# Attention scores: separate query and key stacks with a zero-padded key stack, full-array score matmuls, constant rows carried through DRAM scratch, and the bias row sharing the probability buffer

A Trainium2 kernel in raw Bass, reviewed for correctness before it was run.

## The reference

~~~python
import numpy as np
import jax
import jax.numpy as jnp
def _softmax(x, axis=-1):
    return jax.nn.softmax(x, axis=axis)
def _gelu(x):
    return jax.nn.gelu(x, approximate=True)
def _silu(x):
    return jax.nn.silu(x)
def _sigmoid(x):
    return jax.nn.sigmoid(x)
def _layernorm(x, axis=-1, eps=1e-05):
    m = jnp.mean(x, axis=axis, keepdims=True)
    v = jnp.var(x, axis=axis, keepdims=True)
    return (x - m) / jnp.sqrt(v + eps)
def _scatter_add(tgt, idx, src, axis=0):
    return tgt.at[idx].add(src)
def _segment_sum(src, seg, n):
    return jax.ops.segment_sum(src, seg, n)
kernel_name = 'mk_hybrid_d1_jaxref_r8_825406'
def setup_inputs(seed: int=0):
    np.random.seed(seed)
    _w = jnp.asarray
    def _L0_attn_a_setup():
        import jax, jax.numpy as jnp
        import numpy as np
        NEG = -1000000000.0
        def _attention(x, Wq, bq, Wk, bk, Wv, bv, Wo, num_heads=16):
            B, N, E = x.shape
            H = num_heads
            D = E // H
            scale = D ** (-0.5)
            q = (jnp.einsum('bne,fe->bnf', x, Wq) + bq).reshape(B, N, H, D).transpose(0, 2, 1, 3)
            k = (jnp.einsum('bne,fe->bnf', x, Wk) + bk).reshape(B, N, H, D).transpose(0, 2, 1, 3)
            v = (jnp.einsum('bne,fe->bnf', x, Wv) + bv).reshape(B, N, H, D).transpose(0, 2, 1, 3)
            scores = jnp.einsum('bhqd,bhkd->bhqk', q, k) * scale
            scores = scores.at[:, :, 0, -1].set(NEG)
            scores = scores.at[:, :, -1, 0].set(NEG)
            weights = jax.nn.softmax(scores, axis=-1)
            out = jnp.einsum('bhqk,bhkd->bhqd', weights, v)
            out = out.transpose(0, 2, 1, 3).reshape(B, N, E)
            return jnp.einsum('bne,fe->bnf', out, Wo)
        key = jax.random.key(seed)
        ks = jax.random.split(key, 8)
        B, N, E = (4, 256, 128)
        s = E ** (-0.5)
        return {'x': jax.random.normal(ks[0], (B, N, E), jnp.float32), 'Wq': jax.random.normal(ks[1], (E, E), jnp.float32) * s, 'bq': jax.random.normal(ks[2], (E,), jnp.float32) * 0.02, 'Wk': jax.random.normal(ks[3], (E, E), jnp.float32) * s, 'bk': jax.random.normal(ks[4], (E,), jnp.float32) * 0.02, 'Wv': jax.random.normal(ks[5], (E, E), jnp.float32) * s, 'bv': jax.random.normal(ks[6], (E,), jnp.float32) * 0.02, 'Wo': jax.random.normal(ks[7], (E, E), jnp.float32) * s}
    _L0_attn_a_in = _L0_attn_a_setup()
    def _L0_attn_b_setup():
        import jax, jax.numpy as jnp
        import numpy as np
        N_FILTERS = 128
        N_HEADS = 16
        key = jax.random.key(seed)
        k1, k2, k3 = jax.random.split(key, 3)
        x = jax.random.normal(k1, (8, 128, N_FILTERS), dtype=jnp.float32)
        w_qkv = jax.random.normal(k2, (N_FILTERS, N_FILTERS * 3), dtype=jnp.float32) * (0.02 / N_FILTERS) ** 0.5
        w_out = jax.random.normal(k3, (N_FILTERS, N_FILTERS), dtype=jnp.float32) * (0.02 / N_FILTERS) ** 0.5
        return {'x': x, 'w_qkv': w_qkv, 'w_out': w_out}
    _L0_attn_b_in = _L0_attn_b_setup()
    def _L0_ffn_setup():
        import jax, jax.numpy as jnp
        import numpy as np
        TOP_K = 2
        key = jax.random.key(seed)
        ks = jax.random.split(key, 6)
        B, S, D, BN, E = (32, 256, 128, 64, 8)
        return {'x': jax.random.normal(ks[0], (B, S, D), dtype=jnp.float32), 'gate_w': jax.random.normal(ks[1], (E, D), dtype=jnp.float32) * 0.02, 'down_w': jax.random.normal(ks[2], (E, BN, D), dtype=jnp.float32) * 0.02, 'down_b': jax.random.normal(ks[3], (E, BN), dtype=jnp.float32) * 0.02, 'up_w': jax.random.normal(ks[4], (E, D, BN), dtype=jnp.float32) * 0.02, 'up_b': jax.random.normal(ks[5], (E, D), dtype=jnp.float32) * 0.02}
    _L0_ffn_in = _L0_ffn_setup()
    _d = {'L0_attn_a_x': _L0_attn_a_in['x'], 'L0_attn_a_Wq': _L0_attn_a_in['Wq'], 'L0_attn_a_bq': _L0_attn_a_in['bq'], 'L0_attn_a_Wk': _L0_attn_a_in['Wk'], 'L0_attn_a_bk': _L0_attn_a_in['bk'], 'L0_attn_a_Wv': _L0_attn_a_in['Wv'], 'L0_attn_a_bv': _L0_attn_a_in['bv'], 'L0_attn_a_Wo': _L0_attn_a_in['Wo'], 'L0_attn_b_w_qkv': _L0_attn_b_in['w_qkv'], 'L0_attn_b_w_out': _L0_attn_b_in['w_out'], 'L0_ffn_gate_w': _L0_ffn_in['gate_w'], 'L0_ffn_down_w': _L0_ffn_in['down_w'], 'L0_ffn_down_b': _L0_ffn_in['down_b'], 'L0_ffn_up_w': _L0_ffn_in['up_w'], 'L0_ffn_up_b': _L0_ffn_in['up_b']}
    _x0 = _d['L0_attn_a_x']
    _d['L0_attn_a_x'] = jax.random.normal(jax.random.fold_in(jax.random.key(seed), 1), (32, 256, 128), dtype=_x0.dtype)
    del _x0
    return _d
def reference(L0_attn_a_x, L0_attn_a_Wq, L0_attn_a_bq, L0_attn_a_Wk, L0_attn_a_bk, L0_attn_a_Wv, L0_attn_a_bv, L0_attn_a_Wo, L0_attn_b_w_qkv, L0_attn_b_w_out, L0_ffn_gate_w, L0_ffn_down_w, L0_ffn_down_b, L0_ffn_up_w, L0_ffn_up_b):
    def _L0_attn_a_ref(x, Wq, bq, Wk, bk, Wv, bv, Wo):
        import jax, jax.numpy as jnp
        import numpy as np
        NEG = -1000000000.0
        def _attention(x, Wq, bq, Wk, bk, Wv, bv, Wo, num_heads=16):
            B, N, E = x.shape
            H = num_heads
            D = E // H
            scale = D ** (-0.5)
            q = (jnp.einsum('bne,fe->bnf', x, Wq) + bq).reshape(B, N, H, D).transpose(0, 2, 1, 3)
            k = (jnp.einsum('bne,fe->bnf', x, Wk) + bk).reshape(B, N, H, D).transpose(0, 2, 1, 3)
            v = (jnp.einsum('bne,fe->bnf', x, Wv) + bv).reshape(B, N, H, D).transpose(0, 2, 1, 3)
            scores = jnp.einsum('bhqd,bhkd->bhqk', q, k) * scale
            scores = scores.at[:, :, 0, -1].set(NEG)
            scores = scores.at[:, :, -1, 0].set(NEG)
            weights = jax.nn.softmax(scores, axis=-1)
            out = jnp.einsum('bhqk,bhkd->bhqd', weights, v)
            out = out.transpose(0, 2, 1, 3).reshape(B, N, E)
            return jnp.einsum('bne,fe->bnf', out, Wo)
        return _attention(x, Wq, bq, Wk, bk, Wv, bv, Wo, num_heads=16)
    def _L0_attn_b_ref(x, w_qkv, w_out):
        import jax, jax.numpy as jnp
        import numpy as np
        N_FILTERS = 128
        N_HEADS = 16
        b, n, c = x.shape
        h = N_HEADS
        d = c // h
        qkv = jnp.einsum('bnc,ce->bne', x, w_qkv)
        q, k, v = jnp.split(qkv, 3, axis=-1)
        to_heads = lambda t: t.reshape(b, n, h, d).transpose(0, 2, 1, 3)
        q, k, v = (to_heads(q), to_heads(k), to_heads(v))
        scale = jnp.sqrt(jnp.asarray(c, jnp.float32))
        attn = jnp.einsum('bhnd,bhmd->bhnm', q, k) / scale
        attn = jax.nn.softmax(attn, axis=-1)
        out = jnp.einsum('bhnm,bhmd->bhnd', attn, v)
        out = out.transpose(0, 2, 1, 3).reshape(b, n, c)
        return jnp.einsum('bnc,co->bno', out, w_out)
    def _L0_ffn_ref(x, gate_w, down_w, down_b, up_w, up_b):
        import jax, jax.numpy as jnp
        import numpy as np
        TOP_K = 2
        pooled = x.mean(axis=1)
        gate = jax.nn.softmax(pooled @ gate_w.T, axis=-1)
        top_w, top_i = jax.lax.top_k(gate, TOP_K)
        top_w = top_w / (top_w.sum(axis=-1, keepdims=True) + 1e-08)
        Wd = down_w[top_i]
        bd = down_b[top_i]
        Wu = up_w[top_i]
        bu = up_b[top_i]
        h = jax.nn.gelu(jnp.einsum('bsd,bkcd->bksc', x, Wd) + bd[:, :, None, :], approximate=False)
        h = h * top_w[:, :, None, None]
        out = jnp.einsum('bksc,bkdc->bsd', h, Wu)
        out = out + (top_w[:, :, None] * bu).sum(axis=1)[:, None, :]
        return out
    x = L0_attn_a_x
    x = x + _L0_attn_a_ref(_layernorm(x, axis=-1), L0_attn_a_Wq, L0_attn_a_bq, L0_attn_a_Wk, L0_attn_a_bk, L0_attn_a_Wv, L0_attn_a_bv, L0_attn_a_Wo)
    x = x + _L0_ffn_ref(_layernorm(x, axis=-1), L0_ffn_gate_w, L0_ffn_down_w, L0_ffn_down_b, L0_ffn_up_w, L0_ffn_up_b)
    x = x + _L0_attn_b_ref(_layernorm(x, axis=-1), L0_attn_b_w_qkv, L0_attn_b_w_out)
    x = x + _L0_ffn_ref(_layernorm(x, axis=-1), L0_ffn_gate_w, L0_ffn_down_w, L0_ffn_down_b, L0_ffn_up_w, L0_ffn_up_b)
    return x
_drawn_inputs = setup_inputs
def setup_inputs(seed=0):
    import zlib
    import numpy as np
    out = dict(_drawn_inputs(seed))
    spreads = {}
    factors = {'L0_attn_a_bq': 8.0,
     'L0_attn_a_bk': 64.0,
     'L0_attn_b_w_qkv': 8.0,
     'L0_attn_b_w_out': 8.0,
     'L0_ffn_down_b': 23.333}
    for name, (base, spread) in spreads.items():
        noise = np.random.default_rng([zlib.crc32(name.encode()), seed]).standard_normal(out[name].shape)
        drawn = base * np.exp(spread * noise) if base else spread * noise
        out[name] = jnp.asarray(drawn.astype(out[name].dtype))
    for name, factor in factors.items():
        out[name] = (out[name] * factor).astype(out[name].dtype)
    return out
~~~

## The kernel before

This version passed the check below.

Parts that the change does not touch are left out, as marked.

~~~python
import numpy as np
import concourse.bass as bass
from concourse import mybir
from contextlib import ExitStack
FP32 = mybir.dt.float32
BF16 = mybir.dt.bfloat16
U32 = mybir.dt.uint32
ALU = mybir.AluOpType
ACT = mybir.ActivationFunctionType
AX = mybir.AxisListType
P = 128
ITEMS, TOKENS, WIDTH = 32, 256, 128
TILES = TOKENS // P
HEADS, HEAD = 16, 8
PAIRS = HEADS // 2
EXPERTS, HIDDEN, TOP = 8, 64, 2
EPS = 1e-5
NEG = -1.0e30
Q_PARTS = (0, 0, 0, 1, 1, 2)
K_PARTS = (0, 1, 2, 0, 1, 0)
SLOTS = len(Q_PARTS)
BLOCK = 64
MASK_ROW = SLOTS * HEAD
MAX_ROW = MASK_ROW + 2
SCORE_ROWS = MAX_ROW
RING = 4
GROUPS, PER_GROUP = 4, 4
def rows_of_constants():
    tail = np.zeros((2, BLOCK - MASK_ROW, 2, TOKENS), np.float32)
    tail[0, 0, 0, 0] = NEG
    tail[0, 1, 0, TOKENS - 1] = NEG
    tail[:, 0, 1, TOKENS - 1] = 1.0
    tail[:, 1, 1, 0] = 1.0
    tail[:, 2:5, 1, :] = 1.0
    return tail
def build(nc, x_in, attn_w, attn_b, gate_w, down_w, down_b, up_w, up_b, tail_c, ident_c, iota_c, out):
    ctx = ExitStack()
    with ctx:
        def sb(name, shape, dt=FP32):
            return ctx.enter_context(nc.sbuf_tensor(name, shape, dt))
        def sem(name):
            return ctx.enter_context(nc.semaphore(name))
        x = sb("x", [P, ITEMS * TILES, WIDTH])
        normT = sb("normT", [P, ITEMS, TOKENS])
        pooled = sb("pooled", [P, ITEMS])
        stack = [sb(f"stack{r}", [P, 2, PAIRS, TOKENS], BF16) for r in range(RING)]
        values = [sb(f"values{r}", [P, TILES, HEADS, 32]) for r in range(RING)]
        qk32 = [sb(f"qk32_{i}", [P, 2, TOKENS]) for i in range(2)]
        rest = [sb(f"rest{i}", [P, 2, TOKENS]) for i in range(2)]
        parts = [sb(f"parts{i}", [P, 3, 2, TOKENS], BF16) for i in range(2)]
        probs = [sb(f"probs{i}", [P, PER_GROUP, TILES, TOKENS]) for i in range(2)]
        xn = [sb(f"xn{i}", [P, TILES, WIDTH]) for i in range(2)]
        yn = [sb(f"yn{i}", [P, TILES, WIDTH]) for i in range(2)]
        xnT = [sb(f"xnT{i}", [P, TOKENS]) for i in range(2)]
        raw = [sb(f"raw{i}", [P, TILES, 6]) for i in range(4)]
        mv = [sb(f"mv{i}", [P, TILES, 2]) for i in range(4)]
        varp = [sb(f"varp{i}", [P, TILES]) for i in range(4)]
        rstd = [sb(f"rstd{i}", [P, TILES]) for i in range(4)]
        nmax = [sb(f"nmax{i}", [P, TILES, HEADS]) for i in range(2)]
        mrest = [sb(f"mrest{i}", [P, TILES * HEADS]) for i in range(2)]
        mparts = [sb(f"mparts{i}", [P, TILES * 2, 3, PAIRS], BF16) for i in range(2)]
        maxT = [sb(f"maxT{i}", [2 * 3 * PAIRS, TOKENS], BF16) for i in range(2)]
        oT = [sb(f"oT{i}", [P, GROUPS, TOKENS]) for i in range(2)]
        rsum = sb("rsum", [P, TILES, HEADS])
        o = sb("o", [P, TILES, WIDTH])
        onT = sb("onT", [P, TOKENS])
        wa = sb("wa", [P, 4 * WIDTH + 3])
        wb = sb("wb", [P, 4 * WIDTH])
        bqs = sb("bqs", [P, 1])
# ... lines 70 to 88 left out
        tsum = sb("tsum", [ITEMS, 1])
        wt = sb("wt", [ITEMS, TOP])
        wide = sb("wide", [ITEMS, TOP, HIDDEN])
        hot = sb("hot", [ITEMS, TOP, EXPERTS])
        mix = sb("mix", [ITEMS, EXPERTS])
        weight = sb("weight", [P, ITEMS])
        hotT = sb("hotT", [EXPERTS, TOP + 1, ITEMS])
        biasd = sb("biasd", [P, ITEMS])
        biasu = sb("biasu", [ITEMS, WIDTH])
        biasrow = sb("biasrow", [1, ITEMS * WIDTH])
        index = sb("index", [1, ITEMS * TOP], U32)
        wd = [sb(f"wd{i}", [P, TOP, HIDDEN]) for i in range(2)]
        wu = [sb(f"wu{i}", [P, WIDTH]) for i in range(2)]
        hT = [sb(f"hT{i}", [P, TOKENS]) for i in range(2)]
        scratch = [nc.dram_tensor(f"scratch{i}", [2 * SLOTS, P, TOKENS], BF16, kind="Internal").ap() for i in range(2)]
        banks = [ctx.enter_context(nc.psum_tensor(f"bank{i}", [P, 512], FP32)) for i in range(8)]
        s_bank, t_bank, o_bank, m_bank = banks[0:2], banks[2:4], banks[4:6], banks[6:8]
        x_dram = x_in.rearrange("b (t p) d -> p (b t) d", p=P)
        out_dram = out.rearrange("b (t p) d -> p (b t) d", p=P)
        apart = {}
        def wait_apart(engine, signal, value):
            if not isinstance(value, int):
                if engine.engine not in apart:
                    apart[engine.engine] = engine.alloc_register("apart")
                register = apart[engine.engine]
# ... lines 114 to 116 left out
            engine.wait_ge(signal, value)
        consts_in = sem("consts_in")
        x_in_sem = sem("x_in_sem")
        set_up = sem("set_up")
        with nc.Block() as block:
            @block.sync
            def _(sp):
                for i in range(4):
                    n = ITEMS * TILES // 4
                    sp.dma_start(x[:, i * n:(i + 1) * n, :], x_dram[:, i * n:(i + 1) * n, :]).then_inc(x_in_sem, 16)
                sp.wait_ge(x_in_sem, 64)
            @block.scalar
            def _(act):
# ... lines 130 to 132 left out
                loads += [(up_sb[HIDDEN * k:HIDDEN * (k + 1), :, :], up_w[:, :, :]) for k in range(TOP)]
                for dst, src in loads:
                    act.dma_start(dst, src).then_inc(consts_in, 16)
                act.wait_ge(consts_in, 16 * len(loads))
                nc.scalar.mul(bqs[:, :], wa[:, 512:513], float(HEAD) ** -0.5)
                nc.scalar.copy(identb[:, :], ident[:, :])
            @block.gpsimd
            def _(pool):
                nc.gpsimd.memset(minus_half[:, :], -0.5)
                nc.gpsimd.memset(ones[:, :], 1.0)
                for r in range(RING):
                    nc.gpsimd.memset(values[r][:, :, :, HEAD + 1:], 0.0)
                    nc.gpsimd.memset(values[r][:, :, :, HEAD:HEAD + 1], 1.0)
        def attention(name, w, bias, scale, masked):
            BACK, AHEAD, LOOP0 = 2, 5, 4
            ROUNDS = (ITEMS - AHEAD - LOOP0) // RING
            LOOP1 = LOOP0 + ROUNDS * RING
            def s(what):
                return sem(f"{name}_{what}")
            raw_done, mv_done = s("raw_done"), s("mv_done")
            var_done, rstd_done, xn_ready = s("var_done"), s("rstd_done"), s("xn_ready")
            xT_done, xnT_ready = s("xT_done"), s("xnT_ready")
            qk_done, qk32_ready, hi_ready = s("qk_done"), s("qk32_ready"), s("hi_ready")
            v_done, v_ready = s("v_done"), s("v_ready")
            rest_done, mid_done, parts_ready = s("rest_done"), s("mid_done"), s("parts_ready")
            bounced = [s(f"bounced{i}") for i in range(2)]
            stack_in = [s(f"stack_in{i}") for i in range(2)]
            tail_in = s("tail_in")
            s_done, max_done = s("s_done"), s("max_done")
            mhi_done, mrest_done, mmid_done, mparts_ready = s("mhi_done"), s("mrest_done"), s("mmid_done"), s("mparts_ready")
            mT_done, maxT_ready = s("mT_done"), s("maxT_ready")
            max_in = [s(f"max_in{i}") for i in range(2)]
            t_done, exp_done = s("t_done"), s("exp_done")
            pv_done, oT_ready = s("pv_done"), s("oT_ready")
            on_done = [s(f"on_done{t}") for t in range(TILES)]
            rsum_done, o_ready = s("rsum_done"), s("o_ready")
            oT2_done, onT_ready = s("oT2_done"), s("onT_ready")
            wo_done, x_ready = s("wo_done"), s("x_ready")
            raw2, mv2, var2, rstd2, yn_ready = s("raw2"), s("mv2"), s("var2"), s("rstd2"), s("yn_ready")
            yT_done, yT_ready = s("yT_done"), s("yT_ready")
            wq, wk, wv, wo = (w[:, i * WIDTH:(i + 1) * WIDTH] for i in range(4))
            def steps(engine, emit):
                def peeled(n):
                    emit(n, n % RING, lambda k: 0 <= n + k < ITEMS, lambda k: (n + k) // 2)
                for n in range(-AHEAD, LOOP0):
                    peeled(n)
                with engine.Fori(0, ROUNDS) as i:
                    for u in range(RING):
                        emit(i * RING + (LOOP0 + u), (LOOP0 + u) % RING, lambda k: True,
                             lambda k: i * (RING // 2) + (LOOP0 + u + k) // 2)
                for n in range(LOOP1, ITEMS + BACK):
                    peeled(n)
            def tiles_of(item):
                return bass.ds(item * TILES, TILES)
            def tile_of(item, t):
                return bass.ds(item * TILES + t, 1)
            with nc.Block() as block:
                @block.sync
                def _(sp):
                    for r in range(RING):
                        for par in range(2):
                            rows = slice(BLOCK * par + MASK_ROW, BLOCK * (par + 1))
                            for qk in range(2):
                                src = tail_c[0 if masked else 1, :, qk, :].unsqueeze(1).broadcast_to([BLOCK - MASK_ROW, PAIRS, TOKENS])
                                sp.dma_start(stack[r][rows, qk, :, :], src).then_inc(tail_in, 16)
                    sp.wait_ge(tail_in, 16 * 4 * RING)
                    def step(n, r, live, half):
                        if live(3):
                            D = scratch[(r + 3) % 2]
                            sp.wait_ge(bounced[(r + 3) % 2], half(3) * 96 + 96)
                            if live(-1):
                                sp.wait_ge(t_done, (n - 1) * HEADS + HEADS)
                            for par in range(2):
                                for qk in range(2):
                                    src = D[SLOTS * qk:SLOTS * (qk + 1)].rearrange("s (x d j) t -> s x d (j t)", x=2, d=HEAD)[:, par]
                                    dst = stack[(r + 3) % RING][BLOCK * par:BLOCK * par + MASK_ROW, qk].rearrange("p j t -> p (j t)")
                                    sp.dma_start(dst, src).then_inc(stack_in[(r + 3) % 2], 16)
                        if live(1):
                            sp.wait_ge(maxT_ready, (n + 1) + 1)
                            for par in range(2):
                                dst = stack[(r + 1) % RING][BLOCK * par + MAX_ROW:BLOCK * par + MAX_ROW + 3, 0, :, :]
                                sp.dma_start(dst, maxT[(r + 1) % 2][3 * PAIRS * par:3 * PAIRS * (par + 1), :]).then_inc(max_in[(r + 1) % 2], 16)
                        if live(4):
                            D, i = scratch[(r + 4) % 2], (r + 4) % 2
                            sp.wait_ge(parts_ready, (n + 4) + 1)
                            if live(2):
                                sp.wait_ge(stack_in[(r + 2) % 2], half(2) * 64 + 64)
                            at = 0
                            for part in range(3):
                                count = Q_PARTS.count(part)
                                q_src = parts[i][:, part, 0].unsqueeze(1).broadcast_to([P, count, TOKENS])
                                sp.dma_start(D[at:at + count].rearrange("s p t -> p s t"), q_src).then_inc(bounced[(r + 4) % 2], 16)
                                k_src = parts[i][:, 0:count, 1]
                                sp.dma_start(D[SLOTS + at:SLOTS + at + count].rearrange("s p t -> p s t"), k_src).then_inc(bounced[(r + 4) % 2], 16)
                                at += count
                    steps(sp, step)
                @block.gpsimd
                def _(pool):
                    def split(src, tmp, hi, mid, lo, hi_done, rest_d, mid_d, lo_d, item):
                        pool.wait_ge(hi_done, item + 1)
                        nc.gpsimd.tensor_tensor(tmp, src, hi, ALU.subtract).then_inc(rest_d, 1)
                        wait_apart(pool, rest_d, item + 1)
                        nc.gpsimd.tensor_scalar(mid, tmp, 1.0, 0.0, ALU.mult, ALU.add).then_inc(mid_d, 1)
                        pool.wait_ge(mid_d, item + 1)
                        nc.gpsimd.tensor_tensor(lo, tmp, mid, ALU.subtract).then_inc(lo_d, 1)
                    def inverse_deviation(item, i, mv_d, var_d, rstd_d):
                        wait_apart(pool, mv_d, item + 1)
                        nc.gpsimd.tensor_scalar(varp[i][:, :], mv[i][:, :, 1], 1.0, EPS, ALU.mult, ALU.add).then_inc(var_d, 1)
                        pool.wait_ge(var_d, item + 1)
                        nc.gpsimd.tensor_tensor(rstd[i][:, :], varp[i][:, :], minus_half[:, :], ALU.pow).then_inc(rstd_d, 1)
                    def step(n, r, live, half):
                        if live(1):
                            i = (r + 1) % 2
                            if live(-1):
                                pool.wait_ge(mT_done, (n - 1) + 1)
                            wait_apart(pool, max_done, (n + 1) * HEADS + HEADS)
                            src = nmax[i][:, :, :].rearrange("p t (x j) -> p (t x) j", x=2)
                            tmp = mrest[i][:, :].rearrange("p (a j) -> p a j", j=PAIRS)
                            nc.gpsimd.tensor_scalar(mparts[i][:, :, 0, :], src, 1.0, 0.0, ALU.mult, ALU.add).then_inc(mhi_done, 1)
                            split(src, tmp, mparts[i][:, :, 0, :], mparts[i][:, :, 1, :], mparts[i][:, :, 2, :],
                                  mhi_done, mrest_done, mmid_done, mparts_ready, n + 1)
# ... lines 254 to 264 left out
                def _(dve):
# ... lines 266 to 269 left out
                    def aggregate(item, i, raw_d, mv_d):
                        wait_apart(dve, raw_d, item + 1)
                        for t in range(TILES):
                            last = nc.vector.bn_aggr(mv[i][:, t, :], raw[i][:, t, :])
                        last.then_inc(mv_d, 1)
                    def normalise(item, i, dst, rstd_d, dst_d):
                        dve.wait_ge(rstd_d, item + 1)
                        for t in range(TILES):
                            last = nc.vector.tensor_scalar(dst[:, t:t + 1, :], x[:, tile_of(item, t), :], mv[i][:, t, 0:1],
                                                           rstd[i][:, t:t + 1], ALU.subtract, ALU.mult)
                        last.then_inc(dst_d, 1)
                    def step(n, r, live, half):
                        for p in range(PAIRS):
                            if live(2):
                                i = (r + 2) % 2
                                if p == 0 and live(0):
                                    dve.wait_ge(mparts_ready, n + 1)
                                for h in (2 * p, 2 * p + 1):
                                    dve.wait_ge(s_done, (n + 2) * HEADS + (h + 1))
                                    src = s_bank[h % 2][:, :].rearrange("p (t k) -> p t k", t=TILES)
                                    at = (h % 2) * PAIRS + h // 2
                                    nc.vector.tensor_reduce(nmax[i][:, :, at:at + 1], src, axis=AX.X, op=ALU.max,
                                                            negate=True).then_inc(max_done, 1)
                            if p == 0 and live(5):
                                stats(n + 5, (r + 5) % 2, raw_done, mv_done)
                            if p == 1 and live(5):
                                aggregate(n + 5, (r + 5) % 2, raw_done, mv_done)
                            if p == 5 and live(5):
                                if live(3):
                                    dve.wait_ge(xT_done, (n + 3) + 1)
                                normalise(n + 5, (r + 5) % 2, xn[(r + 5) % 2], rstd_done, xn_ready)
                            if live(-1) and p in (2, 4):
                                t = (1, 0)[p // 4]
                                bank = m_bank[1] if t == 1 else m_bank[0]
                                dve.wait_ge(on_done[t], (n - 1) + 1)
                                both = bank[:, :].rearrange("p (h c) -> p h c", c=32)
                                if live(-2):
                                    dve.wait_ge(oT2_done, (n - 2) + 1)
                                k = 0 if t == 1 else 1
                                nc.vector.reciprocal(rsum[:, t, :], both[:, :, HEAD]).then_inc(rsum_done, 1)
                                dve.wait_ge(rsum_done, (n - 1) * TILES + k + 1)
                                nc.vector.tensor_tensor(o[:, t, :].rearrange("p (h d) -> p h d", d=HEAD), both[:, :, 0:HEAD],
                                                        rsum[:, t, :].unsqueeze(2).broadcast_to([P, HEADS, HEAD]),
                                                        ALU.mult).then_inc(o_ready, 1)
                            if p == 6 and live(-1):
                                dve.wait_ge(wo_done, (n - 1) + 1)
                                xs = x[:, tiles_of(n - 1), :]
                                nc.vector.tensor_tensor(xs, xs, m_bank[1][:, 0:TOKENS].rearrange("p (t d) -> p t d", t=TILES),
                                                        ALU.add).then_inc(x_ready, 1)
                            if p == 3 and live(-2):
                                wait_apart(dve, x_ready, (n - 2) + 1)
                                stats(n - 2, 2 + r % 2, raw2, mv2)
                            if p == 4 and live(-2):
                                aggregate(n - 2, 2 + r % 2, raw2, mv2)
                            if p == 5 and live(-2):
                                if live(-4):
                                    dve.wait_ge(yT_done, (n - 4) + 1)
                                normalise(n - 2, 2 + r % 2, yn[r % 2], rstd2, yn_ready)
                    steps(dve, step)
                @block.scalar
                def _(act):
                    def step(n, r, live, half):
                        for p in range(PAIRS):
                            if live(0):
                                for h in (2 * p, 2 * p + 1):
# ... lines 335 to 337 left out
                                    elif c == 0 and live(-1):
                                        act.wait_ge(pv_done, (n - 1) * GROUPS + (g + 3))
                                    act.wait_ge(t_done, n * HEADS + (h + 1))
                                    nc.scalar.activation(probs[g % 2][:, c, :, :], t_bank[h % 2][:, :].rearrange("p (k q) -> p k q", k=TILES),
                                                         ACT.Exp).then_inc(exp_done, 1)
# ... lines 343 to 350 left out
                            if p == 0 and live(1):
# ... lines 352 to 354 left out
                                nc.scalar.copy(maxT[(r + 1) % 2][:, :],
                                               m_bank[1][:, :].bitcast(BF16)[0:6 * PAIRS, 0:TOKENS]).then_inc(maxT_ready, 1)
                            if p == 1 and live(4):
                                i = (r + 4) % 2
                                act.wait_ge(qk_done, (n + 4) + 1)
                                if live(2):
                                    act.wait_ge(parts_ready, (n + 2) + 1)
                                    act.wait_ge(bounced[(r + 2) % 2], half(2) * 96 + 96)
                                src = m_bank[0][:, :].rearrange("p (a t) -> p a t", a=2)
                                for dst, signal in ((qk32[i], qk32_ready), (parts[i][:, 0], hi_ready)):
# ... lines 365 to 373 left out
                            if p == 2 and live(3):
# ... lines 375 to 377 left out
                                nc.scalar.copy(values[(r + 3) % RING][:, :, :, 0:HEAD].rearrange("p t h d -> p (t h) d"),
                                               m_bank[0][:, 0:TOKENS].rearrange("p (a d) -> p a d", d=HEAD)).then_inc(v_ready, 1)
                            if p == 4 and live(0):
                                values_out(n, r % 2, 1)
# ... lines 382 to 398 left out
                def _(pe):
                    def weigh(item, r, g):
                        pe.wait_ge(exp_done, item * HEADS + PER_GROUP * (g + 1))
                        for k in range(TILES):
                            for c in range(PER_GROUP):
                                last = nc.tensor.matmul(o_bank[g % 2][32 * c:32 * (c + 1), 0:TOKENS],
                                                        values[r % RING][:, k, PER_GROUP * g + c, :], probs[g % 2][:, c, k, :],
                                                        start=(k == 0), stop=(k == TILES - 1))
                        last.then_inc(pv_done, 1)
                    def transpose_sums(item, i, t, bank):
                        for g in range(GROUPS):
                            last = nc.tensor.transpose(bank[:, g * P:(g + 1) * P], oT[i][:, g, t * P:(t + 1) * P], ident[:, :])
                        last.then_inc(on_done[t], 1)
                    def step(n, r, live, half):
                        for p in range(PAIRS):
                            if live(0):
                                if p == 0:
                                    pe.wait_ge(max_in[r % 2], half(0) * 32 + 32)
                                for k in range(TILES):
                                    for h in (2 * p, 2 * p + 1):
                                        rows = slice(BLOCK * (h % 2), BLOCK * (h % 2 + 1))
                                        if k == 0 and h >= 2:
                                            pe.wait_ge(exp_done, n * HEADS + (h - 1))
                                        elif k == 0 and live(-1):
                                            pe.wait_ge(exp_done, (n - 1) * HEADS + (h + 15))
                                        last = nc.tensor.matmul(t_bank[h % 2][:, k * TOKENS:(k + 1) * TOKENS],
                                                                stack[r][rows, 1, p, k * P:(k + 1) * P], stack[r][rows, 0, p, :],
                                                                start=(k == 0), stop=(k == TILES - 1))
                                        if k == TILES - 1:
                                            last.then_inc(t_done, 1)
                            if live(2):
                                z = stack[(r + 2) % RING]
                                if p == 0:
                                    pe.wait_ge(stack_in[(r + 2) % 2], half(2) * 64 + 64)
                                for t in range(TILES):
                                    for h in (2 * p, 2 * p + 1):
                                        rows = slice(BLOCK * (h % 2), BLOCK * (h % 2) + SCORE_ROWS)
                                        if t == 0 and h >= 2:
                                            pe.wait_ge(max_done, (n + 2) * HEADS + (h - 1))
                                        elif t == 0 and live(1):
                                            pe.wait_ge(max_done, (n + 1) * HEADS + (h + 15))
                                        last = nc.tensor.matmul(s_bank[h % 2][:, t * TOKENS:(t + 1) * TOKENS],
                                                                z[rows, 0, p, t * P:(t + 1) * P], z[rows, 1, p, :],
                                                                start=(t == 0), stop=(t == TILES - 1))
                                        if t == TILES - 1:
                                            last.then_inc(s_done, 1)
                            if p == 0 and live(-1):
                                if live(-1):
                                    pe.wait_ge(oT_ready, (n - 1) * GROUPS + 2)
                                weigh(n - 1, r - 1, 3)
                            if p == 0 and live(4):
                                pe.wait_ge(xn_ready, (n + 4) + 1)
                                if live(-3):
                                    pe.wait_ge(yT_ready, (n - 3) + 1)
                                if live(-2):
                                    pe.wait_ge(o_ready, (n - 2) * TILES + 2)
                                elif live(2):
                                    pe.wait_ge(v_ready, (n + 2) + 1)
                                if live(3):
                                    pe.wait_ge(hi_ready, (n + 3) + 1)
                                for t in range(TILES):
                                    last = nc.tensor.transpose(m_bank[0][:, t * P:(t + 1) * P], xn[(r + 4) % 2][:, t, :], ident[:, :])
                                last.then_inc(xT_done, 1)
                            if p == 0 and live(1):
# ... lines 463 to 537 left out
        def feed_forward(name, store):
# ... lines 539 to 541 left out
            with nc.Block() as block:
                @block.tensor
                def _(pe):
                    nc.tensor.matmul(banks[0][0:ITEMS, 0:EXPERTS], pooled[:, :], gate_sb[:, :], start=True, stop=True).then_inc(pe_g, 1)
                    pe.wait_ge(dve_g, 14)
                    nc.tensor.transpose(banks[1][:, 0:ITEMS], wide[:, :, :].rearrange("p a b -> p (a b)"), ident[0:ITEMS, 0:ITEMS])
                    for k in range(TOP):
                        nc.tensor.transpose(banks[2][0:EXPERTS, k * ITEMS:(k + 1) * ITEMS], hot[:, k, :], ident[0:ITEMS, 0:ITEMS])
                    nc.tensor.transpose(banks[2][0:EXPERTS, TOP * ITEMS:(TOP + 1) * ITEMS], mix[:, :], ident[0:ITEMS, 0:ITEMS]).then_inc(pe_g, 1)
                    pe.wait_ge(dve_g, 16)
                    for k in range(TOP):
                        nc.tensor.matmul(banks[3][HIDDEN * k:HIDDEN * (k + 1), 0:ITEMS], downb_sb[:, :], hotT[:, k, :], start=True, stop=True)
                    nc.tensor.matmul(banks[4][0:ITEMS, 0:WIDTH], hotT[:, TOP, :], upb_sb[:, :], start=True, stop=True).then_inc(pe_g, 1)
                @block.scalar
                def _(act):
                    act.wait_ge(dve_g, 3)
                    nc.scalar.activation(e[:, :], logit[:, :], ACT.Exp, bias=nbest[:, :], accum_out=esum[:, :]).then_inc(act_g, 1)
                @block.vector
                def _(dve):
                    count = [0]
                    def link(ins):
                        count[0] += 1
                        ins.then_inc(dve_g, 1)
                        dve.wait_ge(dve_g, count[0])
                    dve.wait_ge(pe_g, 1)
                    link(nc.vector.tensor_scalar(logit[:, :], banks[0][0:ITEMS, 0:EXPERTS], 1.0 / TOKENS, None, ALU.mult))
                    link(nc.vector.max(best[:, :], logit[:, :]))
                    link(nc.vector.tensor_scalar(nbest[:, :], best[:, 0:1], -1.0, None, ALU.mult))
                    dve.wait_ge(act_g, 1)
                    link(nc.vector.reciprocal(tsum[:, :], esum[:, :]))
                    link(nc.vector.tensor_scalar(gate[:, :], e[:, :], tsum[:, :], None, ALU.mult))
# ... lines 573 to 583 left out
                    link(nc.vector.scalar_tensor_tensor(out=mix[:, :], in0=hot[:, 1, :], scalar=wt[:, 1:2], in1=mix[:, :],
                                                        op0=ALU.mult, op1=ALU.add))
                    dve.wait_ge(pe_g, 2)
                    link(nc.vector.tensor_copy(weight[:, :], banks[1][:, 0:ITEMS]))
                    link(nc.vector.tensor_copy(hotT[:, :, :].rearrange("p a b -> p (a b)"), banks[2][0:EXPERTS, 0:(TOP + 1) * ITEMS]))
                    dve.wait_ge(pe_g, 3)
                    link(nc.vector.tensor_copy(biasd[:, :], banks[3][:, 0:ITEMS]))
                    link(nc.vector.tensor_copy(biasu[:, :], banks[4][0:ITEMS, 0:WIDTH]))
                @block.sync
                def _(sp):
                    sp.wait_ge(dve_g, 7)
                    sp.dma_start(index[0:1, :].rearrange("a (n k) -> a n k", k=TOP), which[:, 0:TOP]).then_inc(dma_g, 16)
                    sp.wait_ge(dve_g, 18)
                    sp.dma_start(biasrow[0:1, :], biasu[:, :]).then_inc(dma_g, 16)
                    sp.wait_ge(dma_g, 32)
            wd_ready, wu_ready = s("wd_ready"), s("wu_ready")
            down_done, h_ready, up_done, x_ready, stored = s("down_done"), s("h_ready"), s("up_done"), s("x_ready"), s("stored")
            UNROLL, LOOP0 = 2, 3
            ROUNDS = (ITEMS - 1 - LOOP0) // UNROLL
# ... lines 603 to 612 left out
            with nc.Block() as block:
# ... lines 614 to 625 left out
                @block.vector
                def _(dve):
                    def step(n, i, live):
                        if live(1):
                            j = (i + 1) % 2
                            if live(-1):
                                dve.wait_ge(up_done, (n - 1) + 1)
                            for k in range(TOP):
                                half = slice(HIDDEN * k, HIDDEN * (k + 1))
# ... lines 635 to 638 left out
                        if live(-1):
                            dve.wait_ge(up_done, (n - 1) + 1)
                            xs = x[:, bass.ds((n - 1) * TILES, TILES), :]
                            src = banks[4 + (i + 1) % 2][:, 0:TOKENS].rearrange("p (t d) -> p t d", t=TILES)
                            nc.vector.tensor_tensor(xs, xs, src, ALU.add).then_inc(x_ready, 1)
                    steps(dve, step)
                @block.scalar
# ... lines 646 to 655 left out
                def _(pe):
                    def step(n, i, live):
                        if live(0):
# ... lines 659 to 661 left out
                            nc.tensor.matmul(banks[i][:, 0:TOKENS], wd[i][:, :, :].rearrange("p a b -> p (a b)"),
                                             normT[:, bass.ds(n, 1), :], start=True, stop=True).then_inc(down_done, 1)
                        if live(-1):
                            j = (i + 1) % 2
# ... lines 666 to 669 left out
                            acc = banks[4 + j]
                            nc.tensor.matmul(acc[:, 0:TOKENS].rearrange("p (t d) -> p t d", t=TILES), ones[0:1, :],
                                             biasrow[0:1, bass.ds((n - 1) * WIDTH, WIDTH)].unsqueeze(1).broadcast_to([1, TILES, WIDTH]),
                                             start=True, stop=False, skip_group_check=True)
                            for t in range(TILES):
                                last = nc.tensor.matmul(acc[:, t * P:(t + 1) * P], hT[j][:, t * P:(t + 1) * P], wu[j][:, :],
                                                        start=False, stop=(t == TILES - 1), skip_group_check=True)
                            last.then_inc(up_done, 1)
                    steps(pe, step)
                @block.sync
                def _(sp):
                    if store:
                        def step(n, i, live):
                            if live(-1):
                                sp.wait_ge(x_ready, (n - 1) + 1)
                                at = bass.ds((n - 1) * TILES, TILES)
                                sp.dma_start(out_dram[:, at, :], x[:, at, :]).then_inc(stored, 16)
                        steps(sp, step)
                        sp.wait_ge(stored, 16 * ITEMS)
        attention("a", wa, True, float(HEAD) ** -0.5, True)
        feed_forward("fa", False)
        attention("b", wb, False, float(WIDTH) ** -0.5, False)
        feed_forward("fb", True)
def kernel(L0_attn_a_x, L0_attn_a_Wq, L0_attn_a_bq, L0_attn_a_Wk, L0_attn_a_bk, L0_attn_a_Wv, L0_attn_a_bv, L0_attn_a_Wo,
           L0_attn_b_w_qkv, L0_attn_b_w_out, L0_ffn_gate_w, L0_ffn_down_w, L0_ffn_down_b, L0_ffn_up_w, L0_ffn_up_b):
# ... lines 695 to 703 left out
    arrays = {
# ... lines 705 to 716 left out
        "iota": np.tile(np.arange(EXPERTS, dtype=np.float32), (ITEMS, 1)),
# ... lines 718 to 720 left out
    args = [nc.dram_tensor(k, v.shape, mybir.dt.from_np(v.dtype), kind="ExternalInput").ap() for k, v in arrays.items()]
    out = nc.dram_tensor("out", (ITEMS, TOKENS, WIDTH), FP32, kind="ExternalOutput").ap()
# ... lines 723 to 726 left out
~~~

## The change

The change makes every score matmul use all 128 contraction rows. The key stack keeps the two heads of a pair in separate columns, with zeros in the other head's rows, so one 512-column matmul scores both heads for a query tile. Mask and max rows are written once into two extra slots of the DRAM scratch and arrive with each stack load. That load also resets the max rows to zero before the first score pass. The bias row moves into the probability buffer to pay for the larger key stack.

~~~diff
--- before.py
+++ after.py
@@ -21,9 +21,9 @@
 SLOTS = len(Q_PARTS)
 BLOCK = 64
 MASK_ROW = SLOTS * HEAD
 MAX_ROW = MASK_ROW + 2
-SCORE_ROWS = MAX_ROW
+ALL_SLOTS = BLOCK // HEAD
 RING = 4
 GROUPS, PER_GROUP = 4, 4
 def rows_of_constants():
     tail = np.zeros((2, BLOCK - MASK_ROW, 2, TOKENS), np.float32)
@@ -42,14 +42,16 @@
             return ctx.enter_context(nc.semaphore(name))
         x = sb("x", [P, ITEMS * TILES, WIDTH])
         normT = sb("normT", [P, ITEMS, TOKENS])
         pooled = sb("pooled", [P, ITEMS])
-        stack = [sb(f"stack{r}", [P, 2, PAIRS, TOKENS], BF16) for r in range(RING)]
+        q_stack = [sb(f"q_stack{r}", [P, PAIRS, TOKENS], BF16) for r in range(RING)]
+        k_stack = [sb(f"k_stack{r}", [P, PAIRS, 2, TOKENS], BF16) for r in range(RING)]
         values = [sb(f"values{r}", [P, TILES, HEADS, 32]) for r in range(RING)]
         qk32 = [sb(f"qk32_{i}", [P, 2, TOKENS]) for i in range(2)]
         rest = [sb(f"rest{i}", [P, 2, TOKENS]) for i in range(2)]
         parts = [sb(f"parts{i}", [P, 3, 2, TOKENS], BF16) for i in range(2)]
-        probs = [sb(f"probs{i}", [P, PER_GROUP, TILES, TOKENS]) for i in range(2)]
+        probs_both = sb("probs", [P, 2, PER_GROUP, TILES, TOKENS])
+        probs = [probs_both[:, i] for i in range(2)]
         xn = [sb(f"xn{i}", [P, TILES, WIDTH]) for i in range(2)]
         yn = [sb(f"yn{i}", [P, TILES, WIDTH]) for i in range(2)]
         xnT = [sb(f"xnT{i}", [P, TOKENS]) for i in range(2)]
         raw = [sb(f"raw{i}", [P, TILES, 6]) for i in range(4)]
@@ -94,14 +96,24 @@
         weight = sb("weight", [P, ITEMS])
         hotT = sb("hotT", [EXPERTS, TOP + 1, ITEMS])
         biasd = sb("biasd", [P, ITEMS])
         biasu = sb("biasu", [ITEMS, WIDTH])
-        biasrow = sb("biasrow", [1, ITEMS * WIDTH])
+        biasrow = probs_both[0:1].rearrange("p a b c d -> p (a b c d)")
         index = sb("index", [1, ITEMS * TOP], U32)
         wd = [sb(f"wd{i}", [P, TOP, HIDDEN]) for i in range(2)]
         wu = [sb(f"wu{i}", [P, WIDTH]) for i in range(2)]
         hT = [sb(f"hT{i}", [P, TOKENS]) for i in range(2)]
-        scratch = [nc.dram_tensor(f"scratch{i}", [2 * SLOTS, P, TOKENS], BF16, kind="Internal").ap() for i in range(2)]
+        scratch = {m: [nc.dram_tensor(f"scratch{m}{i}", [2 * ALL_SLOTS, P, TOKENS], BF16, kind="Internal").ap() for i in range(2)]
+                   for m in range(2)}
+        tail_in = sem("tail_in")
+        def constant_rows(sp, m):
+            for D in scratch[m]:
+                for qk in range(2):
+                    for at in range(SLOTS, ALL_SLOTS):
+                        src = tail_c[m, (at - SLOTS) * HEAD:(at - SLOTS + 1) * HEAD, qk, :].unsqueeze(1).broadcast_to([HEAD, PAIRS, TOKENS])
+                        for par in range(2):
+                            dst = D[ALL_SLOTS * qk + at].rearrange("(x d j) t -> x d j t", x=2, d=HEAD)[par]
+                            sp.dma_start(dst, src).then_inc(tail_in, 16)
         banks = [ctx.enter_context(nc.psum_tensor(f"bank{i}", [P, 512], FP32)) for i in range(8)]
         s_bank, t_bank, o_bank, m_bank = banks[0:2], banks[2:4], banks[4:6], banks[6:8]
         x_dram = x_in.rearrange("b (t p) d -> p (b t) d", p=P)
         out_dram = out.rearrange("b (t p) d -> p (b t) d", p=P)
@@ -140,8 +152,11 @@
             def _(pool):
                 nc.gpsimd.memset(minus_half[:, :], -0.5)
                 nc.gpsimd.memset(ones[:, :], 1.0)
                 for r in range(RING):
+                    for par in range(2):
+                        others = k_stack[r][BLOCK * (1 - par):BLOCK * (2 - par), :, par, :]
+                        nc.gpsimd.memset(others.bitcast(FP32), 0.0)
                     nc.gpsimd.memset(values[r][:, :, :, HEAD + 1:], 0.0)
                     nc.gpsimd.memset(values[r][:, :, :, HEAD:HEAD + 1], 1.0)
         def attention(name, w, bias, scale, masked):
             BACK, AHEAD, LOOP0 = 2, 5, 4
@@ -156,9 +171,8 @@
             v_done, v_ready = s("v_done"), s("v_ready")
             rest_done, mid_done, parts_ready = s("rest_done"), s("mid_done"), s("parts_ready")
             bounced = [s(f"bounced{i}") for i in range(2)]
             stack_in = [s(f"stack_in{i}") for i in range(2)]
-            tail_in = s("tail_in")
             s_done, max_done = s("s_done"), s("max_done")
             mhi_done, mrest_done, mmid_done, mparts_ready = s("mhi_done"), s("mrest_done"), s("mmid_done"), s("mparts_ready")
             mT_done, maxT_ready = s("mT_done"), s("maxT_ready")
             max_in = [s(f"max_in{i}") for i in range(2)]
@@ -188,33 +202,31 @@
                 return bass.ds(item * TILES + t, 1)
             with nc.Block() as block:
                 @block.sync
                 def _(sp):
-                    for r in range(RING):
-                        for par in range(2):
-                            rows = slice(BLOCK * par + MASK_ROW, BLOCK * (par + 1))
-                            for qk in range(2):
-                                src = tail_c[0 if masked else 1, :, qk, :].unsqueeze(1).broadcast_to([BLOCK - MASK_ROW, PAIRS, TOKENS])
-                                sp.dma_start(stack[r][rows, qk, :, :], src).then_inc(tail_in, 16)
-                    sp.wait_ge(tail_in, 16 * 4 * RING)
+                    if masked:
+                        constant_rows(sp, 0)
+                    sp.wait_ge(tail_in, 16 * 16 if masked else 2 * 16 * 16)
                     def step(n, r, live, half):
                         if live(3):
-                            D = scratch[(r + 3) % 2]
+                            D = scratch[0 if masked else 1][(r + 3) % 2]
                             sp.wait_ge(bounced[(r + 3) % 2], half(3) * 96 + 96)
                             if live(-1):
                                 sp.wait_ge(t_done, (n - 1) * HEADS + HEADS)
                             for par in range(2):
-                                for qk in range(2):
-                                    src = D[SLOTS * qk:SLOTS * (qk + 1)].rearrange("s (x d j) t -> s x d (j t)", x=2, d=HEAD)[:, par]
-                                    dst = stack[(r + 3) % RING][BLOCK * par:BLOCK * par + MASK_ROW, qk].rearrange("p j t -> p (j t)")
-                                    sp.dma_start(dst, src).then_inc(stack_in[(r + 3) % 2], 16)
+                                rows = slice(BLOCK * par, BLOCK * (par + 1))
+                                q_src, k_src = (D[ALL_SLOTS * qk:ALL_SLOTS * (qk + 1)].rearrange("s (x d j) t -> s x d (j t)", x=2, d=HEAD)[:, par]
+                                                for qk in range(2))
+                                sp.dma_start(q_stack[(r + 3) % RING][rows, :, :].rearrange("p j t -> p (j t)"),
+                                             q_src).then_inc(stack_in[(r + 3) % 2], 16)
+                                sp.dma_start(k_stack[(r + 3) % RING][rows, :, par, :], k_src).then_inc(stack_in[(r + 3) % 2], 16)
                         if live(1):
                             sp.wait_ge(maxT_ready, (n + 1) + 1)
                             for par in range(2):
-                                dst = stack[(r + 1) % RING][BLOCK * par + MAX_ROW:BLOCK * par + MAX_ROW + 3, 0, :, :]
+                                dst = q_stack[(r + 1) % RING][BLOCK * par + MAX_ROW:BLOCK * par + MAX_ROW + 3, :, :]
                                 sp.dma_start(dst, maxT[(r + 1) % 2][3 * PAIRS * par:3 * PAIRS * (par + 1), :]).then_inc(max_in[(r + 1) % 2], 16)
                         if live(4):
-                            D, i = scratch[(r + 4) % 2], (r + 4) % 2
+                            D, i = scratch[0 if masked else 1][(r + 4) % 2], (r + 4) % 2
                             sp.wait_ge(parts_ready, (n + 4) + 1)
                             if live(2):
                                 sp.wait_ge(stack_in[(r + 2) % 2], half(2) * 64 + 64)
                             at = 0
@@ -222,9 +234,9 @@
                                 count = Q_PARTS.count(part)
                                 q_src = parts[i][:, part, 0].unsqueeze(1).broadcast_to([P, count, TOKENS])
                                 sp.dma_start(D[at:at + count].rearrange("s p t -> p s t"), q_src).then_inc(bounced[(r + 4) % 2], 16)
                                 k_src = parts[i][:, 0:count, 1]
-                                sp.dma_start(D[SLOTS + at:SLOTS + at + count].rearrange("s p t -> p s t"), k_src).then_inc(bounced[(r + 4) % 2], 16)
+                                sp.dma_start(D[ALL_SLOTS + at:ALL_SLOTS + at + count].rearrange("s p t -> p s t"), k_src).then_inc(bounced[(r + 4) % 2], 16)
                                 at += count
                     steps(sp, step)
                 @block.gpsimd
                 def _(pool):
@@ -283,14 +295,13 @@
                             if live(2):
                                 i = (r + 2) % 2
                                 if p == 0 and live(0):
                                     dve.wait_ge(mparts_ready, n + 1)
-                                for h in (2 * p, 2 * p + 1):
-                                    dve.wait_ge(s_done, (n + 2) * HEADS + (h + 1))
-                                    src = s_bank[h % 2][:, :].rearrange("p (t k) -> p t k", t=TILES)
-                                    at = (h % 2) * PAIRS + h // 2
-                                    nc.vector.tensor_reduce(nmax[i][:, :, at:at + 1], src, axis=AX.X, op=ALU.max,
-                                                            negate=True).then_inc(max_done, 1)
+                                for t in range(TILES):
+                                    dve.wait_ge(s_done, (n + 2) * HEADS + (2 * p + t + 1))
+                                    src = s_bank[t][:, :].rearrange("p (x k) -> p x k", x=2)
+                                    dst = nmax[i][:, t, :].rearrange("p (x j) -> p x j", x=2)[:, :, p:p + 1]
+                                    nc.vector.tensor_reduce(dst, src, axis=AX.X, op=ALU.max, negate=True).then_inc(max_done, 1)
                             if p == 0 and live(5):
                                 stats(n + 5, (r + 5) % 2, raw_done, mv_done)
                             if p == 1 and live(5):
                                 aggregate(n + 5, (r + 5) % 2, raw_done, mv_done)
@@ -415,34 +426,30 @@
                                 if p == 0:
                                     pe.wait_ge(max_in[r % 2], half(0) * 32 + 32)
                                 for k in range(TILES):
                                     for h in (2 * p, 2 * p + 1):
-                                        rows = slice(BLOCK * (h % 2), BLOCK * (h % 2 + 1))
                                         if k == 0 and h >= 2:
                                             pe.wait_ge(exp_done, n * HEADS + (h - 1))
                                         elif k == 0 and live(-1):
                                             pe.wait_ge(exp_done, (n - 1) * HEADS + (h + 15))
                                         last = nc.tensor.matmul(t_bank[h % 2][:, k * TOKENS:(k + 1) * TOKENS],
-                                                                stack[r][rows, 1, p, k * P:(k + 1) * P], stack[r][rows, 0, p, :],
+                                                                k_stack[r][:, p, h % 2, k * P:(k + 1) * P], q_stack[r][:, p, :],
                                                                 start=(k == 0), stop=(k == TILES - 1))
                                         if k == TILES - 1:
                                             last.then_inc(t_done, 1)
                             if live(2):
-                                z = stack[(r + 2) % RING]
+                                z = (r + 2) % RING
                                 if p == 0:
                                     pe.wait_ge(stack_in[(r + 2) % 2], half(2) * 64 + 64)
                                 for t in range(TILES):
-                                    for h in (2 * p, 2 * p + 1):
-                                        rows = slice(BLOCK * (h % 2), BLOCK * (h % 2) + SCORE_ROWS)
-                                        if t == 0 and h >= 2:
-                                            pe.wait_ge(max_done, (n + 2) * HEADS + (h - 1))
-                                        elif t == 0 and live(1):
-                                            pe.wait_ge(max_done, (n + 1) * HEADS + (h + 15))
-                                        last = nc.tensor.matmul(s_bank[h % 2][:, t * TOKENS:(t + 1) * TOKENS],
-                                                                z[rows, 0, p, t * P:(t + 1) * P], z[rows, 1, p, :],
-                                                                start=(t == 0), stop=(t == TILES - 1))
-                                        if t == TILES - 1:
-                                            last.then_inc(s_done, 1)
+                                    use = 2 * p + t
+                                    if use >= 2:
+                                        pe.wait_ge(max_done, (n + 2) * HEADS + (use - 1))
+                                    elif live(1):
+                                        pe.wait_ge(max_done, (n + 1) * HEADS + (use + 15))
+                                    nc.tensor.matmul(s_bank[t][:, :], q_stack[z][:, p, t * P:(t + 1) * P],
+                                                     k_stack[z][:, p, :, :].rearrange("p x t -> p (x t)"),
+                                                     start=True, stop=True).then_inc(s_done, 1)
                             if p == 0 and live(-1):
                                 if live(-1):
                                     pe.wait_ge(oT_ready, (n - 1) * GROUPS + 2)
                                 weigh(n - 1, r - 1, 3)
@@ -677,8 +684,11 @@
                             last.then_inc(up_done, 1)
                     steps(pe, step)
                 @block.sync
                 def _(sp):
+                    if not store:
+                        constant_rows(sp, 1)
+                        sp.wait_ge(tail_in, 2 * 16 * 16)
                     if store:
                         def step(n, i, live):
                             if live(-1):
                                 sp.wait_ge(x_ready, (n - 1) + 1)
~~~

## The check

The check is the build for the chip, then a run in the instruction-level simulator with its race detector on. The run must end, and the outputs must be finite and agree with the reference within bounds. The ways it can end:

A. it passes
B. a data race: two accesses to the same memory (SBUF, PSUM or DRAM) that nothing orders, a PSUM bank conflict among them
C. a semaphore race: a wait that different increments can meet, or an increment or clear that is not ordered with a wait and can change what the wait sees
D. deadlock or hang: instructions wait on each other for ever, whether the build finds the cycle, the simulator stops, or the run times out
E. NaN or inf turns up in an output or on the way
F. wrong values: finite, but they differ from the reference by more than the check allows
G. a read of memory that was never written or still holds another tile's data, or an access out of bounds
H. the build refuses the kernel: no space, an operand or instruction that the hardware rules do not allow, or a check of the builder such as low-precision accumulation
I. the chip stops the program with an error

## The review, before the run

**SBUF space.** The old `stack` took 4 × 8192 = 32768 bytes per partition. The new `q_stack` and `k_stack` take 4 × 4096 + 4 × 8192 = 49152. Dropping the separate `biasrow` returns 16384, so the net change is zero.

**Max rows.** The score pass now contracts rows 50..52, where the key side is 1. The query side must therefore be 0 at that time. Each load writes all 64 rows per parity, zeros included. The `max_in` DMA follows `maxT_ready`, which follows all `max_done` and so all `s_done` of that item. Safe.

**Cross-head terms.** The memset covers rows of `1 - par` in column `par`, and the load covers rows `par` in column `par`. All of `k_stack` is written before it is read. The query values facing the zeros are finite (NEG is -1e30), so no NaN arises.

**Stack reuse.** Item n+3 takes the slot of n-1, behind `sp.wait_ge(t_done, (n - 1) * HEADS + HEADS)`. Four DMAs of 16 match `half(3)`-style steps of 64 on `stack_in`. Scratch reuse still waits on `stack_in` of n+2, and `bounced` stays at 6 × 16 = 96.

**`tail_in`.** `constant_rows` issues 2 × 2 × 2 × 2 = 16 DMAs, or 256 counts. The waits are 256 in the first attention, 512 in the first feed-forward and 512 in the second attention. The constants land in slots 6 and 7 of each half, and the bounce writes only slots 0..5. Row 48 + i receives tail row i, as before.

**Score banks.** Use `2p + t` writes `s_bank[t]`. It waits for `use - 1` within the item, or `use + 15` of the previous item. The vector engine reduces in the same order and increments 16 times per item. The output is one full 512-column fp32 bank with `start=True`. Column `x * 8 + p` of `nmax` matches the old `at`. No cycle of waits appears.

**T pass.** Its PSUM flags and waits are unchanged; only its operands grew to 128 rows.

**`biasrow` alias.** 2 × 4 × 2 × 256 = 4096 = ITEMS × WIDTH. Attention and feed-forward use it in different Blocks. Dynamic slices of an AP already occur on `out_dram`.

**`others.bitcast(FP32)`.** The pair step is 512 bf16, the run is 256 and the start is 0 or 256, all even. The earlier bitcast went from wide to narrow, so this direction is new, but it divides cleanly.

**Least trusted place.** This is the key load, `sp.dma_start(k_stack[(r + 3) % RING][rows, :, par, :], k_src)`.
- The destination is 64 partitions × 8 pairs (step 512) × 256.
- The source is 8 slots (step 32768) × 8 dims × 2048.
- The slot step is twice the 16384 elements of one parity, so slots cannot merge with dims.
- On the destination, pairs cannot merge with tokens, because the other parity lies between them.
- The common factoring is therefore [8, 8, 8, 256], which is four dims.

Each side alone reduces to three dims, [64, 8, 256] and [8, 64, 256], but with different splits.

Every other DMA shown has a common factoring of at most three dims. The query load is [8, 8, 2048], the old load was [6, 8, 2048], the bounce is [128, count, 256], and `max_in` is [3, 8, 256]. The code loops over parity, q/k and slot `at`, and merges `(j t)` by hand, which keeps those DMAs within three. `constant_rows` taken over both slots at once would have the same four-dim form, and it is split.

That pattern suggests the builder balances the two sides of a DMA only up to three dims. If so, the key load is refused when it is traced. If the builder accepts a fourth dim or differing splits, nothing else found here fails.

A 0.41, B 0.03, C 0.01, D 0.01, E 0.01, F 0.02, G 0.02, H 0.48, I 0.01

Forecast: H

## The result

The version failed with a data race.

~~~text
RaceCondition: Serialization hazard (Pool instruction with Q7 core 4 writing SBUF partitions 64-79 then Pool instruction with Q7 core 0 writing SBUF partitions 64-79): the earlier instruction is Pool instruction #5 and engine Pool is only synchronized with Pool instructions through #4 when the current instruction issues; two Q7 cores both reading, or both writing, the same 16 SBUF partitions at the same time can corrupt data and hang the Pool engine (seen on trn2 hardware). Make the Pool engine wait for the earlier instruction's completion before it issues the current one.
Earlier instruction:
I-74 :  PL Memset out=[dt.float32@minus_half_set:[[2, 128], [1, 2]]] mode=Const constant=3204448256 
Current instruction:
I-76 :  PL Memset out=[dt.float32@k_stack0_set+131072:[[2048, 64], [256, 8], [1, 128]]] mode=Const constant=0 
~~~

## The repair

A later version passed the same check. Against the failing version:

~~~diff
--- before.py
+++ after.py
@@ -147,23 +147,26 @@
                     act.dma_start(dst, src).then_inc(consts_in, 16)
                 act.wait_ge(consts_in, 16 * len(loads))
                 nc.scalar.mul(bqs[:, :], wa[:, 512:513], float(HEAD) ** -0.5)
                 nc.scalar.copy(identb[:, :], ident[:, :])
             @block.gpsimd
             def _(pool):
                 nc.gpsimd.memset(minus_half[:, :], -0.5)
                 nc.gpsimd.memset(ones[:, :], 1.0)
                 for r in range(RING):
+                    nc.gpsimd.memset(values[r][:, :, :, HEAD + 1:], 0.0)
+                    nc.gpsimd.memset(values[r][:, :, :, HEAD:HEAD + 1], 1.0)
+            @block.vector
+            def _(dve):
+                for r in range(RING):
                     for par in range(2):
                         others = k_stack[r][BLOCK * (1 - par):BLOCK * (2 - par), :, par, :]
-                        nc.gpsimd.memset(others.bitcast(FP32), 0.0)
-                    nc.gpsimd.memset(values[r][:, :, :, HEAD + 1:], 0.0)
-                    nc.gpsimd.memset(values[r][:, :, :, HEAD:HEAD + 1], 1.0)
+                        nc.vector.memset(others.bitcast(FP32), 0.0)
         def attention(name, w, bias, scale, masked):
             BACK, AHEAD, LOOP0 = 2, 5, 4
             ROUNDS = (ITEMS - AHEAD - LOOP0) // RING
             LOOP1 = LOOP0 + ROUNDS * RING
             def s(what):
                 return sem(f"{name}_{what}")
             raw_done, mv_done = s("raw_done"), s("mv_done")
             var_done, rstd_done, xn_ready = s("var_done"), s("rstd_done"), s("xn_ready")
             xT_done, xnT_ready = s("xT_done"), s("xnT_ready")
~~~

## Why

**The fault.** It is in the set-up Block, in three new lines on the Pool engine:

`for par in range(2):`
`others = k_stack[r][BLOCK * (1 - par):BLOCK * (2 - par), :, par, :]`
`nc.gpsimd.memset(others.bitcast(FP32), 0.0)`

For `par` = 0 the slice covers partitions 64 to 127. The tool prints this access as offset 131072 with a partition step of 2048. One row of `k_stack` is 8 × 2 × 256 = 4096 bf16, or 2048 fp32, and 131072 / 2048 = 64. The name `k_stack0` gives r = 0, and the start at partition 64 gives par = 0, so I-76 is the first of the new memsets.

**Why the checker objects.** A Pool instruction is shared among eight Q7 cores, 16 partitions each. The message shows that the split is counted from the instruction's own first partition. In I-74, the memset of `minus_half` over 128 partitions from 0, core 4 writes partitions 64-79. In I-76, which starts at 64, core 0 writes those same partitions.

Nothing makes core 0 wait for core 4. Neither memset carries a semaphore increment and no wait stands between them, so Pool is synchronised only through its instruction #4, while `minus_half` is #5. The bytes are disjoint, since two different tensors are involved. The rule, as the message states it, is about two cores both reading, or both writing, the same 16-partition group at one time.

**Why the version before passed.** The Pool memsets of `minus_half` and `values` start at partition 0 and cover all partitions. Among these memsets a 16-partition group therefore belongs to the same core. The split of the key stack by head parity brought the first half-height memset starting at 64 among those shown in the set-up Block.

**More pairs of the same kind.** By the same mapping, for each r the `par` = 0 memset gives partitions 64-127 to cores 0-3. The `values` memsets that follow give them back to cores 4-7, again with no wait. One wait in front of I-76 would therefore leave that second pair open. The run stopped at the first pair, so this is derived and not run.

**The repair.** The loop over `par` moves into a new `@block.vector` body and calls `nc.vector.memset(others.bitcast(FP32), 0.0)`. VectorE has no such division among Q7 cores, so no Pool memset shown in the set-up Block starts off partition 0 any more. This removes the hazard and does not merely hide it.

The zeros still land in the same Block, before attention reads `k_stack`, just as the Pool zeros did. The `values` memsets keep their engine and their text. They show in the diff only because the loop around them was divided.

**What the passing repair settles.** Nothing else in the change was altered. The key load, the `bitcast` to FP32, the `tail_in` counts, the score banks and the `biasrow` alias all stand in a version that passes.

**What stays open.** The shape of `ones` is in the part left out, so whether its memset, between the two named instructions, also conflicts with I-76 is not settled. A repair that keeps the memsets on Pool, with a completion wait at each change of the mapping, was not run.

## On a chip

It may do harm: the tool message says that two Q7 cores writing the same 16 partitions at once can corrupt data and hang the Pool engine, and that this was seen on trn2 hardware. The Trainium skill's GPSIMD Engine Reference supports the missing order, since a core starts the next Pool instruction when its own share is done, but the hazard it describes is a stale read and not two writes to disjoint bytes. How often the two cores would really overlap in this kernel is not shown.

## The review in hindsight

The review closed the new memset by coverage alone: "The memset covers rows of `1 - par` in column `par`, and the load covers rows `par` in column `par`. All of `k_stack` is written before it is read." Under `others.bitcast(FP32)` it checked that the step, the run and the starts divide evenly and noted that the direction is new. It did not ask whether Pool instructions on different tensors, issued in program order on one engine, need ordering.

The code showed where to ask. The slice `BLOCK * (1 - par):BLOCK * (2 - par)` starts at 64 for `par` = 0. It follows the memset of `minus_half` on the same engine with no `then_inc` and no wait, and the `values` memsets after it start at 0 again. Asking which Q7 core writes partitions 64-79 in each of these, counted from each instruction's first partition, would have raised the question. That way of counting, and that writes to disjoint bytes matter, are stated by the tool message and not by the skill page.

The forecast of H rested on "the builder balances the two sides of a DMA only up to three dims", drawn from the shape of the other DMAs. The repaired version keeps the key load unchanged and passes, so that limit does not refuse it. B was given 0.03. The coverage and counts marked safe are not contradicted by the repaired run.

## What to carry to other kernels

When a change adds a Pool instruction that starts at a partition other than 0, work out which Q7 core serves each group of 16 partitions in it and in the unsynchronised Pool instructions before and after it, for memsets like these counting the cores from each instruction's own first partition as the tool message does. If a group changes core and both instructions read it, or both write it, a wait on the earlier instruction's completion or an explicit drain is needed even when the tensors are disjoint, because consecutive Pool instructions are no barrier between the cores. For a plain memset of half the partitions, moving it to VectorE removed the hazard here.
